# A change to a kernel

A Trainium2 kernel in raw Bass. Each change is traced through the code before it is run; then its result is given, and at the end why.

## The inputs

From the reference program:

~~~python
kernel_name = 'mk_vit_tower_cls_d2_tok_img1024_r4_d69e80'
~~~

The reference program's inputs, by name, type and shape:

~~~text
x: float32 [8, 512, 256, 4]
cls_tok: float32 [1, 1, 256]
L0_tok_weight: float32 [256, 4]
L0_tok_weighted_sum: float32 [256, 256]
L0_attn_sf_w: float32 [256, 256]
L0_attn_sf_b: float32 [256]
L0_attn_mask: float32 [256, 256]
L0_attn_wq: float32 [256, 256]
L0_attn_bq: float32 [256]
L0_attn_wk: float32 [256, 256]
L0_attn_bk: float32 [256]
L0_attn_wv: float32 [256, 256]
L0_attn_bv: float32 [256]
L0_attn_wo: float32 [256, 256]
L0_attn_bo: float32 [256]
L0_attn_ff1_w: float32 [1024, 256]
L0_attn_ff1_b: float32 [1024]
L0_attn_ff2_w: float32 [256, 1024]
L0_attn_ff2_b: float32 [256]
L0_attn_g1: float32 [256]
L0_attn_b1: float32 [256]
L0_attn_g2: float32 [256]
L0_attn_b2: float32 [256]
L0_attn_g3: float32 [256]
L0_attn_b3: float32 [256]
L0_ffn_w_gate: float32 [704, 256]
L0_ffn_w_up: float32 [704, 256]
L0_ffn_w_down: float32 [256, 704]
L1_attn_w_in: float32 [1024, 256]
L1_attn_b_in: float32 [1024]
L1_attn_w_conv: float32 [512, 1, 4]
L1_attn_b_conv: float32 [512]
L1_attn_w_xproj: float32 [32, 512]
L1_attn_w_dt: float32 [16, 512]
L1_attn_b_dt: float32 [16]
L1_attn_w_out: float32 [256, 512]
L1_ffn_W_qkv: float32 [256, 768]
L1_ffn_b_qkv: float32 [768]
L1_ffn_W_gate: float32 [256, 8]
L1_ffn_b_gate: float32 [8]
L1_ffn_W_experts: float32 [8, 256, 256]
L1_ffn_b_experts: float32 [8, 256]
~~~

## The kernel

This version passes the check below. Parts that the changes do not touch are left out, as marked.

~~~python
import concourse.bass as bass
from concourse import mybir
from contextlib import ExitStack
import numpy as np
FP32 = mybir.dt.float32
BF16 = mybir.dt.bfloat16
U32 = mybir.dt.uint32
ALU = mybir.AluOpType
ACT = mybir.ActivationFunctionType
AX = mybir.AxisListType.X
P = 128
B, S, D, DP1 = 8, 512, 256, 4
KD = D // P
NH, HD = 16, 16
# ... lines 15 to 18 left out
E = 8
TB = S // P
NT = 1 + B * TB
# ... lines 22 to 43 left out
def past(eng, sem, value):
    if not isinstance(value, int) or value > 0:
        eng.wait_ge(sem, value)
class Chain:
    def __init__(self, eng, sem, base=0):
        self.eng, self.sem, self.base, self.n = eng, sem, base, 0
    def did(self, ins):
        ins.then_inc(self.sem, 1)
        self.n += 1
    def wait(self):
        self.eng.wait_ge(self.sem, self.base + self.n)
    def link(self, ins):
        self.did(ins)
        self.wait()
class Area:
    def __init__(self, nc, name, owed=(), owes=None):
        self.nc, self.name, self.ctx, self.used, self.owed, self.owes = nc, name, ExitStack(), [], owed, owes
# ... lines 61 to 63 left out
    def sem(self, name):
        self.used.append(self.nc.alloc_semaphore(f"{self.name}_{name}"))
        return self.used[-1]
# ... lines 67 to 78 left out
def col(env, name, k=0):
# ... lines 80 to 83 left out
        self.region, self.sem, self.at, self.loads = region, sem, 0, []
# ... lines 85 to 114 left out
def pass_constants(nc, env, io):
    a = Area(nc, "const", owes=env.owed)
    with a.ctx:
        s_in = a.sem("in")
        s_zero = a.sem("zero")
# ... lines 120 to 140 left out
def pass_tokens(nc, env, io):
    a = Area(nc, "tok", owes=env.owed)
    KT = DP1 * KD
    ps = env.ps
    with a.ctx:
# ... lines 146 to 159 left out
        t1 = a.sb("t1", [P, 4])
        s_w, s_fold, s_bias, s_wr, s_bc = (a.sem(n) for n in ("w", "fold", "bias", "wr", "bc"))
# ... lines 162 to 294 left out
class Norm:
    def __init__(self, nc, env, a):
        self.nc, self.env = nc, env
# ... lines 298 to 305 left out
        nc, env = self.nc, self.env
# ... lines 307 to 313 left out
        nc, env = self.nc, self.env
# ... lines 315 to 318 left out
    def apply(self, dve, src, s, u, s_T):
# ... lines 320 to 322 left out
        self.nc.vector.tensor_scalar(self.z[:, u, :], src, self.mv[:, u, 0:1], self.rs[:, u:u + 1],
                                     ALU.subtract, ALU.mult).then_inc(self.s_z, 1)
QK_W = 4 * P
SLOTS = 6
RUNS = ((0, 3), (3, 2), (5, 1))
HG = 4
NG = NH // HG
HALF = NH // 2
# ... lines 331 to 334 left out
def load_stacks(sp, io, m, b, qs, ks, sem, runs=RUNS):
    for at, n in runs:
        rows = slice(0, 2 * HD * n, 2) if at == 0 else slice(2 * HD * (at - 3) + 1, 2 * HD * (at - 3 + n), 2)
# ... lines 338 to 341 left out
def pass_qkv(nc, env, io):
    a = Area(nc, "qkv", owes=env.owed)
    ps = env.ps
    with a.ctx:
# ... lines 346 to 352 left out
        rest = a.sb("rest", [P, 2, QK_W])
        parts = a.sb("parts", [P, 2, 2, SLOTS, P], BF16)
        ln = Norm(nc, env, a)
        s_rep, s_pb, s_bias, s_fold, s_kbd = (a.sem(n) for n in ("rep", "pb", "bias", "fold", "kbd"))
        s_T, s_zT, s_qk, s_v, s_qkf, s_p0, s_rest, s_p1, s_p2, s_va, s_c, s_cls = (
            a.sem(n) for n in ("T", "zT", "qk", "v", "qkf", "p0", "rest", "p1", "p2", "va", "c", "cls"))
        s_out, s_vout, s_cout = a.sems("out", 2), a.sems("vout", 2), a.sems("cout", 2)
        s_took = a.sem("took")
# ... lines 361 to 364 left out
        s_clsp, c_cls, s_v0p, c_v0, s_diag, s_zero = (a.sem(n) for n in ("clsp", "c_cls", "v0p", "c_v0", "diag", "zero"))
# ... lines 366 to 369 left out
        def _(sp):
# ... lines 371 to 374 left out
            def first_loads(s):
                if s == 8:
                    ahead.load_mask(sp, io)
                    sp.wait_ge(s_diag, 16 * 6)
                    sp.wait_ge(s_zero, 1)
# ... lines 380 to 392 left out
            def class_value_rows():
                sp.wait_ge(env.s_blank, 32)
                sp.wait_ge(s_v0p, 1)
                for c in range(3):
                    for half in range(2):
                        sp.dma_start(io["diag_parts"][c, 0:1, half, :].rearrange("b (h x) -> b h x", h=HALF)[:, :, 0:HD + 1],
                                     v0p[:, c, half * HALF * (HD + 1):(half + 1) * HALF * (HD + 1)]
                                     .rearrange("b (h d) -> b h d", d=HD + 1)).then_inc(s_diag, 16)
            for s, u, n in tiles():
                sp.wait_ge(s_p2, s + 1)
                sp.dma_start(io["qk_parts"][:, :, :, s, :].rearrange("m j p t -> p (m j) t"),
                             parts[:, u, :, :, :].rearrange("p m j t -> p (m j) t")).then_inc(s_out[u], 16)
# ... lines 405 to 420 left out
        def _(pe):
# ... lines 422 to 429 left out
            nc.tensor.matmul(ps[:, 6, 0:D], env.ones[0:1, 0:P], bv, start=False, stop=True).then_inc(s_pb, 1)
# ... lines 431 to 475 left out
        def _(act):
# ... lines 477 to 485 left out
            def take_qk(s, u, n):
# ... lines 487 to 501 left out
                nc.scalar.copy(part_of(parts, u, 0), by_block(qkf[:, u, :])).then_inc(s_p0, 1)
            def take_class(b):
# ... lines 504 to 507 left out
                nc.scalar.activation(cls_p[:, b % 2, 0, :], ps[0:NH, 6 + b % 2, :], ACT.Relu).then_inc(s_cls, 1)
# ... lines 509 to 517 left out
        def _(pool):
# ... lines 519 to 522 left out
            def class_value():
# ... lines 524 to 526 left out
                pool.sem_inc(s_took, 1)
                ch.link(nc.gpsimd.tensor_copy(v0p[:, 0, :], row))
                pool.sem_inc(s_took, 1)
                ch.link(nc.gpsimd.tensor_tensor(v0r[:, :], row, v0p[:, 0, :], ALU.subtract))
                pool.sem_inc(s_took, 1)
                ch.link(nc.gpsimd.tensor_copy(v0p[:, 1, :], v0r[:, :]))
                pool.sem_inc(s_took, 1)
                nc.gpsimd.tensor_tensor(v0p[:, 2, :], v0r[:, :], v0p[:, 1, :], ALU.subtract).then_inc(s_v0p, 1)
                pool.wait_ge(s_v0p, 1)
                pool.sem_inc(s_took, 1)
            nc.gpsimd.memset(ahead.vb[:, :, :], 0.0).then_inc(s_zero, 1)
# ... lines 538 to 546 left out
        def _(dve):
# ... lines 548 to 563 left out
            def split(s, u):
                dve.wait_ge(s_p0, s + 1)
                past(dve, s_p2, s - 1)
                nc.vector.tensor_tensor(by_block(rest[:, u, :]), by_block(qkf[:, u, :]), part_of(parts, u, 0), ALU.subtract).then_inc(s_rest, 1)
                dve.wait_ge(s_rest, s + 1)
                nc.vector.tensor_copy(part_of(parts, u, 1), by_block(rest[:, u, :])).then_inc(s_p1, 1)
# ... lines 570 to 577 left out
            def class_part(b, i):
# ... lines 579 to 584 left out
                if i == 0:
                    nc.vector.tensor_tensor(rest_c, whole, part[:, 0, :], ALU.subtract).then_inc(c_cls, 1)
                elif i == 1:
                    nc.vector.tensor_copy(part[:, 1, :], rest_c).then_inc(c_cls, 1)
                else:
                    nc.vector.tensor_tensor(part[:, 2, :], rest_c, part[:, 1, :], ALU.subtract).then_inc(s_clsp, 1)
# ... lines 591 to 620 left out
    def load_stacks(self, sp, io, b, runs=RUNS):
        load_stacks(sp, io, self.n, b, self.qs, self.ks, self.s_stacks, runs)
    def load_values(self, sp, io, b):
        at, f = self.n * HALF * (HD + 1), HALF * (HD + 1)
# ... lines 625 to 632 left out
        self.first = Half(self.area, 0, self.s_stacks[0], self.s_values[0])
        self.causal = self.area.sb("causal", [P, S])
        self.vb = self.area.sb("vb", [NH * SLOTS, 2, HALF * 2 * HD], BF16)
# ... lines 636 to 639 left out
        for at, n in runs:
# ... lines 641 to 647 left out
        for at, n in RUNS:
# ... lines 649 to 652 left out
def pass_causal(nc, env, io):
    a = Area(nc, "causal", owes=env.owed)
    ps = env.ps
    R = HD * SLOTS
    with a.ctx:
        ahead = env.causal
        halves = [ahead.first, Half(a, 1, ahead.s_stacks[1], ahead.s_values[1])]
        s_stacks, s_values, s_const, causal, vb = ahead.s_stacks, ahead.s_values, ahead.s_const, ahead.causal, ahead.vb
# ... lines 661 to 668 left out
        s_w, s_z0, s_prod, s_c8 = (a.sem(n) for n in ("w", "z0", "prod", "c8"))
# ... lines 670 to 672 left out
        STEPS = NG * TB
# ... lines 674 to 679 left out
        def _(sp):
            halves[1].load_stacks(sp, io, 0)
            halves[1].load_values(sp, io, 0)
            sp.dma_start(v0[:, :], io["v_all"][0, 0:B, :]).then_inc(s_w, 16)
            env.ahead["mlp"].start(sp)
            for b in range(1, B):
                if b >= 2:
                    sp.wait_ge(s_pv, STEPS * (b - 2) + TB * (NG - 1) + 1)
                ahead.load_class(sp, io, b)
                for half in range(2):
                    sp.wait_ge(s_sc[HG - 1], STEPS * (b - 1) + STEPS // 2 * (half + 1))
                    halves[half].load_stacks(sp, io, b)
                    sp.wait_ge(s_pv, STEPS * (b - 1) + STEPS // 2 * (half + 1))
# ... lines 693 to 778 left out
        def _(pool):
            pool.wait_ge(s_const, CONSTS)
            for b in range(0, B):
                for g in range(NG):
                    for kt in range(TB):
                        for j in (0, 2):
                            pool.wait_ge(s_relu[j], STEPS * b + TB * g + kt + 1)
# ... lines 786 to 788 left out
        def _(dve):
# ... lines 790 to 792 left out
            dve.sem_inc(s_prod, 1)
# ... lines 794 to 806 left out
            def divide(b, g):
# ... lines 808 to 815 left out
                nc.vector.tensor_tensor(o.rearrange("p t (j d) -> p t j d", d=HD), sums[:, :, :, 0:HD],
                                        den[:, 1, :, :].rearrange("p t (j a) -> p t j a", a=1)
                                        .to_broadcast([P, TB, HG, HD]), ALU.mult).then_inc(s_o, 1)
# ... lines 819 to 827 left out
            dve.wait_ge(s_w, 16)
# ... lines 829 to 839 left out
        self.ch, self.val, self.spacing = ch, val, spacing
# ... lines 841 to 843 left out
def round_blocks(nc, rows, done):
    for q in rows:
        q.ch.did(nc.vector.tensor_reduce(q.top, q.x_blocks, AX, ALU.max, apply_absolute_value=True))
# ... lines 847 to 867 left out
    for q, sem in zip(rows, done):
        q.ch.wait()
        nc.vector.tensor_tensor(q.val, q.val, q.spacing, ALU.subtract).then_inc(sem, 1)
# ... lines 871 to 876 left out
        self.ch, self.val, self.spacing, self.gap = ch, val, spacing, gap
# ... lines 878 to 883 left out
        q.ch.did(nc.vector.tensor_reduce(q.top, q.x_blocks, AX, ALU.max, apply_absolute_value=True))
# ... lines 885 to 893 left out
    for q, sem in zip(rows, masked):
        q.ch.wait()
        nc.vector.tensor_scalar(q.spacing.bitcast(U32), q.val.bitcast(U32), 0x7F800000, None, ALU.bitwise_and).then_inc(sem, 1)
def snap_blocks(dve, nc, rows, gaps, done):
    for q, (sem, value) in zip(rows, gaps):
        dve.wait_ge(sem, value)
        q.ch.did(nc.vector.scalar_tensor_tensor(q.val, q.gap, MAGIC, q.val, ALU.add, ALU.add))
    for q, sem in zip(rows, done):
        q.ch.wait()
        nc.vector.scalar_tensor_tensor(q.val, q.val, MAGIC, q.gap, ALU.subtract, ALU.subtract).then_inc(sem, 1)
NLINKS = 5
def pass_mlp(nc, env, io):
    a = Area(nc, "mlp", owes=env.owed)
    ps = env.ps
    KF = FF // P
    T_O, T_Z, X2, FA, FB, F2 = range(6)
    with a.ctx:
# ... lines 911 to 924 left out
        s_A, s_oT, s_xb, s_B, s_x2, s_C, s_zT, s_fa, s_fb, s_ra, s_rb, s_F2, s_hx, s_h, c_pool = (
# ... lines 926 to 931 left out
        def _(pe):
# ... lines 933 to 939 left out
            def turn_o(s, u):
# ... lines 941 to 944 left out
                last.then_inc(s_A, 1)
# ... lines 946 to 988 left out
        def _(act):
# ... lines 990 to 996 left out
            for s, u, n in tiles():
                act.wait_ge(s_A, s + 1)
# ... lines 999 to 1067 left out
def pass_fp4(nc, env, io):
    a = Area(nc, "fp4", owed=env.owed)
    ps = env.ps
    GW = I4 // 2
    T_Z, G0, U0, T_H, DN = 0, 1, 3, 5, 7
    with a.ctx:
# ... lines 1074 to 1082 left out
        minus = a.sb("minus", [P, 2])
# ... lines 1084 to 1098 left out
        s_rs, s_z, s_zm, s_hm, s_zg, s_hg, c_rs, s_minus, s_free = (
            a.sem(n) for n in ("rsd", "zn", "zm", "hm", "zg", "hg", "c_rsd", "minus", "free"))
        block = a.block()
        @block.sync
        def _(sp):
# ... lines 1104 to 1109 left out
            for i in range(3):
                sp.dma_start(runs[:, i * n:(i + 1) * n, :], zero.to_broadcast([P, n, BLANK * D])).then_inc(env.s_blank_z, 16)
# ... lines 1112 to 1163 left out
        def _(act):
# ... lines 1165 to 1184 left out
            def gaps_h(s, u):
                act.wait_ge(s_hm, s + 1)
                nc.scalar.activation(hgap[:, u, :], hsp[:, u, :], ACT.Relu, bias=minus[:, 0:1], scale=MAGIC).then_inc(s_hg, 1)
            def gaps_z(s, u):
                act.wait_ge(s_zm, s + 1)
                nc.scalar.activation(zgap[:, u, :], zsp[:, u, :], ACT.Relu, bias=minus[:, 0:1], scale=MAGIC).then_inc(s_zg, 1)
# ... lines 1191 to 1216 left out
        def _(pool):
            def blocks(v):
                return v.rearrange("p (n k) -> p n k", k=BLK)
            def statistics(s, u):
# ... lines 1221 to 1224 left out
                nc.gpsimd.tensor_tensor(nm[:, u:u + 1], ln.mv[:, u, 0:1], minus[:, 1:2], ALU.mult).then_inc(c_rs, 1)
# ... lines 1226 to 1250 left out
        def _(dve):
# ... lines 1252 to 1254 left out
            nc.vector.memset(minus[:, 1:2], -1.0).then_inc(s_minus, 1)
# ... lines 1256 to 1299 left out
def pass_ssm_in(nc, env, io):
    a = Area(nc, "ssm", owes=env.owed)
    ps = env.ps
    X0, Z16, T0, PR = 0, 4, 5, 7
    H = DC - 1
    with a.ctx:
# ... lines 1306 to 1466 left out
        def _(dve):
# ... lines 1468 to 1504 left out
            dve.sem_inc(s_xb0, 1)
# ... lines 1506 to 1523 left out
def pass_experts(nc, env, io):
    a = Area(nc, "moe", owed=env.owed)
    ps = env.ps
# ... lines 1527 to 1530 left out
    NZ, NW, NY, NV, NQ, NS = 10, 2, 10, 4, 3, 6
# ... lines 1532 to 1534 left out
    with a.ctx:
# ... lines 1536 to 1554 left out
        rest = a.sb("rest", [P, 2, QK_W])
        parts = a.sb("parts", [P, NQ, 2, SLOTS, P], BF16)
# ... lines 1557 to 1568 left out
        one = a.sb("one", [1, P], BF16)
# ... lines 1570 to 1573 left out
        after = room.rearrange("p a t -> p (a t)")[0:1, 0:2 * NSLOT * E].rearrange("p (n j e) -> p n j e", n=2, e=E)
# ... lines 1575 to 1594 left out
        s_u, s_e, s_l, s_m, s_a, s_ys, s_y0, s_h0, s_mm, s_h, c_dve = (
            a.sem(n) for n in ("u", "e", "l", "m", "a", "ysc", "y0s", "h0", "mm", "h", "c_dve"))
# ... lines 1597 to 1599 left out
        s_T, s_zT, s_g, s_mx, s_ex, s_qk, s_v, s_p0, s_rest, s_p1, s_p2, s_va = (
            a.sem(n) for n in ("T", "zTs", "gs", "mx", "exs", "qk", "vs", "p0", "rests", "p1", "p2", "va"))
        s_lg, s_chosen, s_count, s_place, s_all, s_n, c_g, c_p, c_n = (
            a.sem(n) for n in ("lgs", "chosens", "count", "places", "all", "n", "c_g", "c_p", "c_n"))
        s_slots, s_dT, s_dz, s_dW, s_dM, s_y, s_fsc, s_fmx, s_ones = (
            a.sem(n) for n in ("slots", "dT", "dz", "dW", "dM", "ys", "fsc", "fmx", "ones"))
# ... lines 1606 to 1623 left out
        def _(sp):
# ... lines 1625 to 1630 left out
            def parts_out(s):
                u = (s - 1) % NQ
                sp.wait_ge(s_p2, s)
                sp.dma_start(io["qk_parts"][:, :, :, s, :].rearrange("m j p t -> p (m j) t"),
                             parts[:, u, :, :, :].rearrange("p m j t -> p (m j) t")).then_inc(s_out[u], 16)
# ... lines 1636 to 1672 left out
        def _(pe):
# ... lines 1674 to 1812 left out
            def first_scores(i):
                heads, unit, h, t = env.heads, i // MAXIMA, i // TB % HALF, i % TB
                if i == MAXIMA:
                    pe.wait_ge(heads.s_load[1], LOADED)
                if i == 0:
                    pe.wait_ge(heads.s_load[0], LOADED)
# ... lines 1819 to 1822 left out
                nc.tensor.matmul(ps[:, MB[i % len(MB)], :], heads.qs[0:HD * SLOTS, unit, h, t * P:(t + 1) * P],
                                 heads.ks[0:HD * SLOTS, unit, h, :], start=True, stop=True).then_inc(s_fsc, 1)
# ... lines 1825 to 1832 left out
        def _(act):
# ... lines 1834 to 1838 left out
            nc.scalar.activation(t[:, EX, :], t[:, ABS, :], ACT.Exp, scale=-1.0).then_inc(s_e, 1)
            act.wait_ge(s_e, 1)
# ... lines 1841 to 1866 left out
            def second_part(s):
                act.wait_ge(s_rest, s)
                nc.scalar.copy(part_of(parts, (s - 1) % NQ, 1), by_block(rest[:, s % 2, :])).then_inc(s_p1, 1)
# ... lines 1870 to 1887 left out
            act.wait_ge(s_mx, 1)
            nc.scalar.activation(ex[:, :, :], ex[:, :, :], ACT.Exp).then_inc(s_ex, 1)
            act.wait_ge(s_slots, 1)
            for j in range(NSLOT):
# ... lines 1892 to 1897 left out
                if j >= 4 and j % 4 == 0 and j // 4 - 1 < 2 * HEAD_PIECES:
                    unit, piece = 1 + (j // 4 - 1) // HEAD_PIECES, (j // 4 - 1) % HEAD_PIECES
# ... lines 1900 to 1905 left out
        def _(pool):
            nc.gpsimd.memset(no[:, :], 0.0)
            def deviation(p):
# ... lines 1909 to 1915 left out
                nc.gpsimd.tensor_tensor(nm[:, u, 0:w], no[:, :].to_broadcast([P, w]), nm[:, u, 0:w], ALU.subtract).then_inc(s_rs, 1)
# ... lines 1917 to 1952 left out
        def _(dve):
# ... lines 1954 to 1966 left out
            nc.vector.tensor_scalar(bias_q[:, :], env.cols[:, a0:a0 + KD], 0.25, None, ALU.mult).then_inc(s_n, 1)
            nc.vector.tensor_copy(tri[:, 0, :], pre.tri)
            nc.vector.tensor_scalar(tri[:, 1, :], pre.tri, -1.0, 1.0, ALU.mult, ALU.add)
            dve.wait_ge(s_n, 1)
# ... lines 1971 to 2081 left out
            def weigh():
                nc.vector.tensor_tensor(ex[:, :, :], top[:, :, :], top[:, :, 0:1].to_broadcast([P, NT, E]), ALU.subtract).then_inc(s_mx, 1)
# ... lines 2084 to 2089 left out
            def turned(j):
# ... lines 2091 to 2137 left out
MAXIMA = 4 * HALF
VW = HALF * (HD + 1)
LOADED = STACKS + 16
PARTS = [(at, n, key) for at, n in RUNS for key in range(2)]
HEAD_PIECES = len(PARTS) + 1
class Heads:
    def __init__(self, env, keep):
        rows = HD * SLOTS + 3
        self.qs = env.o.bitcast(BF16)[0:rows, 0:NT - 1, :].rearrange("p (a h) t -> p a h t", a=4)
        self.ks = env.x.bitcast(BF16)[0:rows, 0:NT - 1, :].rearrange("p (a h) t -> p a h t", a=4)
        early, at = env.early[1], 0
# ... lines 2149 to 2157 left out
        self.s_load, self.s_w = keep.sems("load", 4), keep.sem("heads_w")
    def load(self, sp, io, b, half, buf):
        load_stacks(sp, io, half, b, self.qs[:, buf, :, :], self.ks[:, buf, :, :], self.s_load[buf])
        sp.dma_start(self.v[:, buf, :, :], io["v_all"][bass.ds(1 + TB * b, TB), :, half * VW:(half + 1) * VW]
                     .rearrange("n p f -> p n f")).then_inc(self.s_load[buf], 16)
# ... lines 2163 to 2177 left out
    def load_class(self, sp, io):
        sp.dma_start(self.v0, io["v_all"][0, 0:B, :]).then_inc(self.s_w, 16)
        sp.dma_start(self.own, io["own"][0:HALF, 0:VW].rearrange("h (g d) -> h g d", d=HD + 1)).then_inc(self.s_w, 16)
class Slot:
    def __init__(self, s, i=None):
        self.s, self.i = s, i
    def has(self, k):
        return self.i is not None or 0 <= self.s - k < UNITS
    def follows(self):
        return self.i is not None or self.s >= 3
    def n(self, k):
        return self.s - k if self.i is None else 4 * self.i + (self.s - k)
    def b(self, k):
        return (self.s - k) // 2 if self.i is None else 2 * self.i + (self.s - k) // 2
    def half(self, k):
        return (self.s - k) % 2
    def buf(self, k):
        return (self.s - k) % 4
    def turn(self, k):
        return (self.s - k) // 4 if self.i is None else self.i + (self.s - k) // 4
def slots():
    for s in range(1, UNITS + 2):
        yield Slot(s)
def pass_attend(nc, env, io):
    a = Area(nc, "attend", owes=env.keep.used)
    ps = env.ps
    R = HD * SLOTS
# ... lines 2205 to 2210 stand in the diff
        heads = env.heads
        qs, ks, v, room, v0, own = heads.qs, heads.ks, heads.v, heads.room, heads.v0, heads.own
        s_load, s_w = heads.s_load, heads.s_w
        w = a.sb("w", [P, HG, 2, S])
        vbd = a.sb("vbd", [HALF, B, 2, HALF, HD + 1])
        vb = a.sb("vb", [CR, B, 2, HALF * 2 * HD], BF16)
        v0p = a.sb("v0p", [B, 3, 2 * VW], BF16)
        v0r = a.sb("v0r", [B, 2 * VW])
        prod = a.sb("prod", [P, KD, B])
        own_s = a.sb("own_s", [HALF, 2, B])
        mx = a.sb("mx", [P, TB, HALF])
        mm = a.sb("mm", [P, TB, HALF])
        side = a.sb("side", [P, TB, P])
        nparts = a.sb("nparts", [NR + HALF, 3, S], BF16)
        nrest = a.sb("nrest", [NR + HALF, S])
# ... lines 2226 to 2230 left out
        pT = a.sb("pT", [P, TB, P // HALF, HALF])
        t1 = a.sb("t1", [P, 2, HALF, HD + 1])
        oc = a.sb("oc", [1, HALF, HD])
        rc = a.sb("rc", [1, HALF])
        cls = a.sb("cls", [B, D])
# ... lines 2236 to 2241 stand in the diff
        s_msc, s_mx, s_nm, s_A, s_AT, s_np, s_D1, s_P, s_ps, s_B, s_PT, s_C, s_t2, s_D, s_oc, s_oo = (
            a.sem(n) for n in ("msc", "mxs", "nm", "A", "AT", "np", "D1", "P", "pss", "B", "PT", "C", "t2", "D",
                               "ocs", "oo"))
        s_sc, s_p = (a.sems(n, HG) for n in ("sc", "p"))
        land = env.early[0][:, 0:8 * D].rearrange("p (n d) -> p n d", n=8)
        s_land, s_e, s_e1 = a.sems("land", 8), a.sem("e"), a.sem("e1")
        s_pv, s_ctxs, s_t, s_n, s_o, c_max, c_cls, c_div, s_cw, s_took, s_zero, s_cls, s_out, c_parts = (
            a.sem(n) for n in ("pv", "ctxs", "t", "n", "os", "c_max", "c_cls", "c_div", "cws", "took", "zero",
# ... lines 2250 to 2255 stand in the diff
                sp.wait_ge(s_o, NG * b + NG)
                sp.sem_inc(s_took, 1)
                sp.dma_start(io["out"][bass.ds(b, 1), 1:S + 1, :].rearrange("a (t p) d -> p (a t) d", p=P),
# ... lines 2259 to 2264 stand in the diff
                sp.wait_ge(s_v0p, 1)
                for c in range(3):
# ... lines 2267 to 2288 stand in the diff
                    sp.wait_ge(s_np, x.n(1) + 1)
                    past(sp, s_pv, STEPS * (x.n(1) - 1))
                    sp.sem_inc(s_took, 1)
# ... lines 2292 to 2298 stand in the diff
                    heads.load(sp, io, x.b(-2), x.half(2), x.buf(2))
                if x.has(1):
                    sp.wait_ge(s_oc, x.n(1) + 1)
                    sp.sem_inc(s_took, 1)
# ... lines 2303 to 2313 left out
        def _(pe):
            pe.wait_ge(s_prod, 1)
            for half in range(2):
                for m in range(KD):
                    last = nc.tensor.matmul(ps[0:HALF, MISC, half * B:(half + 1) * B],
# ... lines 2319 to 2321 left out
            def max_scores(x, h, t):
# ... lines 2323 to 2325 left out
                done = MAXIMA * (x.n(0) - 2)
                past(pe, s_mx, done + i - RING + 1 if i >= RING else [done + n for n in (-1, 0, -2)][i])
# ... lines 2328 to 2330 left out
            def scores(x, k, j):
# ... lines 2332 to 2335 left out
                if i >= RING:
                    pe.wait_ge(s_p[(i - RING) % HG], STEPS * x.n(2) + (i - RING) // HG + 1)
                else:
                    past(pe, s_p[(2, 3, 1)[i]], STEPS * x.n(2))
                nc.tensor.matmul(ps[:, SC + i % RING, :], ks[:, x.buf(2), HG * g + j, kt * P:(kt + 1) * P],
                                 qs[:, x.buf(2), HG * g + j, :], start=True, stop=True).then_inc(s_sc[j], 1)
            def class_values(n, b, half, k):
# ... lines 2343 to 2349 stand in the diff
                    nc.tensor.matmul(ps[:, CTX, :], vb[:, b, half, 2 * HD * HG * g:2 * HD * HG * (g + 1)],
                                     cwp[:, half, :], start=True, stop=False, skip_group_check=True)
            def values(n, half, buf, k):
                g, kt = k // TB, k % TB
                for j in range(HG):
                    pe.wait_ge(s_p[j], STEPS * n + k + 1)
# ... lines 2356 to 2360 left out
            def turn(group, parity, before, count):
                pe.wait_ge(s_ctxs, group + 1)
                past(pe, before, count)
                for t in range(TB):
                    last = nc.tensor.transpose(ps[:, MISC, t * P:(t + 1) * P], ctx[:, parity, t * P:(t + 1) * P],
                                               env.ident[:, :])
                last.then_inc(s_t, 1)
# ... lines 2368 to 2374 stand in the diff
                        last = nc.tensor.transpose(ps[:, MISC, t * P:(t + 1) * P], side[:, t, :], env.ident[:, :])
                    last.then_inc(s_A, 1)
                if k == 2 and x.follows():
                    turn(2 * x.n(2) - 1, 1, *((s_AT, c + 1) if x.has(1) else (s_oc, UNITS)))
                if k == 4 and x.has(1):
                    pe.wait_ge(s_P, c + 1)
                    past(pe, s_n, 2 * x.n(2))
                    pe.sem_inc(s_took, 1)
                    for t in range(TB):
                        last = nc.tensor.transpose(ps[:, MISC, t * HALF:(t + 1) * HALF], pc[:, t * P:(t + 1) * P],
                                                   env.ident[0:HALF, 0:HALF])
                    last.then_inc(s_B, 1)
                if k == 5 and x.has(1):
                    pe.wait_ge(s_PT, c + 1)
                    pe.sem_inc(s_took, 1)
                    for t in range(TB):
                        last = nc.tensor.matmul(ps[:, MISC, 0:VW], pT[:, t, :, :].rearrange("p a h -> p (a h)"), v[:, x.buf(1), t, :],
                                                start=(t == 0), stop=(t == TB - 1))
# ... lines 2393 to 2406 stand in the diff
                        if j == (2 if k % TB == 1 else 1):
                            side_work(x, k)
                        if j == 3:
                            if k and x.has(2):
                                values(x.n(2), x.half(2), x.buf(2), k - 1)
                            if k == 0 and x.follows():
                                values(x.n(3), x.half(3), x.buf(3), STEPS - 1)
                        if x.s > 1 and x.has(0):
                            max_scores(x, k, j)
                        if x.has(2):
                            scores(x, k, j)
            end = Slot(UNITS - 1)
            values(end.n(0), end.half(0), end.buf(0), STEPS - 1)
            turn(2 * UNITS - 1, 1, s_n, 2 * UNITS - 1)
        @block.scalar
        def _(act):
            def take(group, parity):
                act.wait_ge(s_pv, TB * (group + 1))
                past(act, s_t, group - 1)
                nc.scalar.copy(ctx[:, parity, :], ps[:, CTX, :]).then_inc(s_ctxs, 1)
# ... lines 2427 to 2435 stand in the diff
                    past(act, s_cwp, c)
                    nc.scalar.activation(cw[:, :], turned[0:CR, :], ACT.Exp)
                    nc.scalar.activation(cwp[:, u, :], turned[0:CR, :], ACT.Exp).then_inc(s_cw, 1)
                if k == 3 and x.has(1):
                    act.wait_ge(s_D1, c + 1)
                    past(act, s_B, c)
                    past(act, s_t2, c)
                    nc.scalar.activation(m1[:, 3:4], own_s[:, u, bass.ds(x.b(1), 1)], ACT.Exp, bias=m1[:, 2:3])\
                        .then_inc(s_ps, 1)
                    nc.scalar.activation(pc[:, :], turned[KR:KR + HALF, :], ACT.Exp, bias=m1[:, 2:3]).then_inc(s_P, 1)
# ... lines 2446 to 2448 left out
            for x in slots():
                c, u = x.n(1), x.half(1)
                for k in range(STEPS):
                    kt = k % TB
                    if x.has(2):
                        q = STEPS * x.n(2) + k
# ... lines 2455 to 2474 left out
        def _(pool):
            def add(group, parity, b, g):
                pool.wait_ge(s_n, group + 1)
                pool.wait_ge(s_e, TB * (b + 1))
                pool.sem_inc(s_took, 1)
# ... lines 2480 to 2482 left out
            def parts(x):
                c = x.n(1)
                ch = Chain(pool, c_parts, 3 * c)
                pool.wait_ge(s_AT, c + 1)
                if x.i is not None or c >= 1:
                    pool.wait_ge(s_nmd[1 - x.half(1)], 48 * (x.b(2) + 1))
                past(pool, s_o, 2 * x.n(2) - 1)
                pool.sem_inc(s_took, 1)
                minus = turned[SPLIT, :]
                rest, p = nrest[SPLIT, :], [nparts[SPLIT, i, :] for i in range(3)]
                ch.link(nc.gpsimd.tensor_copy(p[0], minus))
                ch.link(nc.gpsimd.tensor_tensor(rest, minus, p[0], ALU.subtract))
                pool.sem_inc(s_took, 1)
                ch.link(nc.gpsimd.tensor_copy(p[1], rest))
                nc.gpsimd.tensor_tensor(p[2], rest, p[1], ALU.subtract).then_inc(s_np, 1)
                pool.wait_ge(s_np, c + 1)
                pool.sem_inc(s_took, 1)
            def class_weights(x):
                c, u = x.n(1), x.half(1)
                ch = Chain(pool, c_cw, 3 * c)
                pool.wait_ge(s_cw, c + 1)
                pool.sem_inc(s_took, 1)
                ch.link(nc.gpsimd.tensor_tensor(cw[:, :], cw[:, :], cwp[:, u, :], ALU.subtract))
                pool.sem_inc(s_took, 1)
                ch.link(nc.gpsimd.tensor_copy(cwp[32:64, u, :], cw[32:64, :]))
                pool.sem_inc(s_took, 1)
                ch.link(nc.gpsimd.tensor_copy(cw1[64:CR, :], cw[64:CR, :]))
                pool.sem_inc(s_took, 1)
                nc.gpsimd.tensor_tensor(cwp[64:CR, u, :], cw[64:CR, :], cw1[64:CR, :], ALU.subtract).then_inc(s_cwp, 1)
                pool.wait_ge(s_cwp, c + 1)
                pool.sem_inc(s_took, 1)
            ORDER = list(range(1, NT)) + [0]
            def fetch(i):
                s = ORDER[i]
                past(pool, s_e, i - 3)
                for j in range(2):
                    at = 2 * (i % 4) + j
                    nc.gpsimd.indirect_dma_start(land[:, at, :], None, io["sorted"],
                                                 bass.IndirectOffsetOnAxis(ap=env.pos[:, s, j:j + 1], axis=0))\
                        .then_inc(s_land[at], 16)
            def combine(i):
                s, at = ORDER[i], 2 * (i % 4)
                ch = Chain(pool, s_e1, 2 * i)
                for j in range(2):
                    pool.wait_ge(s_land[at + j], 16 * (i // 4 + 1))
                pool.sem_inc(s_took, 1)
                ch.link(nc.gpsimd.tensor_tensor(land[:, at:at + 2, :], land[:, at:at + 2, :],
                                                env.gates[:, s, :].rearrange("p (j a) -> p j a", a=1).to_broadcast([P, 2, D]),
                                                ALU.mult))
                pool.sem_inc(s_took, 1)
                ch.link(nc.gpsimd.tensor_tensor(env.h[:, s, :], env.h[:, s, :], land[:, at, :], ALU.add))
                pool.sem_inc(s_took, 1)
                nc.gpsimd.tensor_tensor(env.h[:, s, :], env.h[:, s, :], land[:, at + 1, :], ALU.add).then_inc(s_e, 1)
            ch = Chain(pool, c_v0)
            pool.wait_ge(s_w, 32)
            pool.sem_inc(s_took, 1)
            ch.link(nc.gpsimd.tensor_copy(v0p[:, 0, :], v0))
            pool.sem_inc(s_took, 1)
            ch.link(nc.gpsimd.tensor_tensor(v0r[:, :], v0, v0p[:, 0, :], ALU.subtract))
            pool.sem_inc(s_took, 1)
            ch.link(nc.gpsimd.tensor_copy(v0p[:, 1, :], v0r[:, :]))
            pool.sem_inc(s_took, 1)
# ... lines 2545 to 2600 stand in the diff
                dve.wait_ge(s_AT, c + 1)
                past(dve, s_P, c)
                nc.vector.tensor_reduce(m1[:, 2:3], wide[KR:KR + HALF, :], AX, ALU.max, negate=True).then_inc(s_D1, 1)
            def class_own(x):
                c, u = x.n(1), x.half(1)
                ch = Chain(dve, c_cls, CL * c)
                dve.wait_ge(s_C, c + 1)
                dve.wait_ge(s_ps, c + 1)
                past(dve, s_D, c)
# ... lines 2610 to 2616 stand in the diff
                c = x.n(1)
                ch = Chain(dve, c_cls, CL * c + 1)
                dve.wait_ge(s_D, c + 1)
                past(dve, s_oo, 16 * c)
                row = ps[0:1, MISC, 0:VW].rearrange("p (h d) -> p h d", d=HD + 1)
                ch.link(nc.vector.reciprocal(rc[:, :], row[:, :, HD:HD + 1].rearrange("p h a -> p (h a)")))
                nc.vector.tensor_tensor(oc[:, :, :], row[:, :, 0:HD],
                                        rc[:, :].rearrange("p (h a) -> p h a", a=1).to_broadcast([1, HALF, HD]),
                                        ALU.mult).then_inc(s_oc, 1)
            def divide(group, parity):
                dve.wait_ge(s_t, group + 1)
                past(dve, s_o, group - 1)
                sums = ps[:, MISC, :].rearrange("p (t j d) -> p t j d", j=HG, d=2 * HD)
                nc.vector.reciprocal(den[:, :, :], sums[:, :, :, HD:HD + 1].rearrange("p t j d -> p t (j d)")).then_inc(c_div, 1)
                dve.wait_ge(c_div, group + 1)
# ... lines 2632 to 2658 stand in the diff
            hs = env.h[:, 1 + TB * (B - 1):NT, HG * HD * (NG - 1):D]
            nc.vector.tensor_tensor(hs, hs, o[:, 1, :, :], ALU.add).then_inc(s_o, 1)
            dve.wait_ge(s_clsin, 16)
            dve.wait_ge(s_e, NT)
# ... lines 2663 to 2666 left out
def build(nc, io):
    keep = Area(nc, "keep")
    with keep.ctx:
        env = Lasting()
        env.keep, env.owed = keep, []
        env.h = keep.sb("h", [P, NT, D])
        env.x = keep.sb("x", [P, NT, D])
        env.o = keep.sb("o", [P, NT, D])
        env.ident = keep.sb("ident", [P, P])
        env.cols = keep.sb("cols", [P, NCOLS])
        env.ones = keep.sb("ones", [P, P])
        env.mhalf = keep.sb("mhalf", [P, 1])
        env.eps = keep.sb("eps", [P, 1])
        env.qk0 = keep.sb("qk0", [P, 4, B])
        env.kbd = keep.sb("kbd", [P, KD, NH])
        env.head_mask = keep.sb("head_mask", [P, KD, NH])
        env.gap = keep.sb("gap", [P, 1])
        env.ps = keep.ctx.enter_context(nc.psum_tensor("ps", [P, 8, 512], FP32))
        env.gap_pool = keep.sb("gap_pool", [P, 1])
        env.first_mx = keep.sb("first_mx", [P, 2, TB, HALF])
# ... lines 2687 to 2690 left out
        env.take_wait_dve, env.take_wait_pool = take_wait_dve, take_wait_pool
        env.early = [keep.sb("early0", [P, 6400]), keep.sb("early1", [P, 5400])]
        env.ahead = {}
# ... lines 2694 to 2711 left out
        at = w.at
# ... lines 2713 to 2717 left out
        at = w.at
        env.pos = env.early[0][:, at:at + 2 * NT].bitcast(U32).rearrange("p (s j) -> p s j", j=2)
        env.gates = env.early[0][:, at + 2 * NT:at + 4 * NT].rearrange("p (s j) -> p s j", j=2)
        env.heads = Heads(env, keep)
        env.cs = env.early[1][:, env.heads.end:env.heads.end + (NT - 1) * GC].rearrange("p (n c) -> p n c", c=GC)
        env.s_blank, env.s_blank_z, env.s_last, env.s_late = (
            keep.sem(n) for n in ("blank", "blank_z", "last", "late"))
        env.planes = env.x.rearrange("p n d -> p (n d)")[:, BLANK * D:BLANK * D + 5 * SEQ].rearrange("p (n t) -> p n t", n=5)
# ... lines 2726 to 2796 left out
    arrays, io = {}, {}
# ... lines 2798 to 2800 left out
        io[name] = nc.dram_tensor(f"in_{name}", a.shape, _mybir.dt.from_np(a.dtype), kind="ExternalInput").ap()
# ... lines 2802 to 2806 left out
def scratch(nc, io):
# ... lines 2808 to 2811 left out
    io["diag"] = nc.dram_tensor("diag", (B, 2, HALF * (HALF + 1) * (HD + 1)), FP32, kind="Internal").ap()
# ... lines 2813 to 2815 left out
~~~

## The check

Each version is built for the chip and then run in the instruction-level simulator with its race detector on. The run must end, and the outputs must be finite and agree with the reference within bounds. A version can fail by a data race, a semaphore race, a deadlock, NaN or inf, wrong values, a read of memory that it has not written, or a refusal by the build. The simulator fills memory that was never written with NaN and refuses most reads of bytes that still belong to an earlier tile.

## Change 1, to the kernel above

~~~diff
--- before.py
+++ after.py
@@ -2205,6 +2205,7 @@
     CR, KR, NR = 72, 96, 104
     SPLIT = slice(KR, NR + HALF)
     GROUPS = ((0, 3), (32, 2), (64, 1))
+    COPIES, PART = KR // HALF, HALF // 2
     RING = 3
     SC, MX, CTX, MISC = 0, RING, 2 * RING, 2 * RING + 1
     with a.ctx:
@@ -2236,6 +2237,7 @@
         ctx, turned, wide = room[:, 0:2, :], room[:, 2, :], heads.wide
         den = a.sb("den", [P, TB, HG])
         o = a.sb("o", [P, 2, TB, HG * HD])
+        s_vbd, s_dparts = a.sem("vbds"), a.sem("dparts")
         s_prod, s_self, s_vb, s_diag, s_clsin, s_v0p, c_v0, s_cwp, c_cw = (
             a.sem(n) for n in ("prods", "self", "vbs", "diag", "clsin", "v0ps", "c_v0", "cwps", "c_cw"))
         s_nmd, s_owns = a.sems("nmd", 2), a.sem("owns")
@@ -2250,6 +2252,8 @@
                                "cls", "out", "c_parts"))
         block = a.block()
         STEPS = 2 * TB
+        def lumps(unit):
+            return min(unit, 2) + 2 * max(unit - 2, 0)
         @block.sync
         def _(sp):
             def store(b):
@@ -2259,6 +2263,7 @@
                              env.h[:, bass.ds(1 + TB * b, TB), :]).then_inc(s_out, 16)
             def class_rows():
                 sp.wait_ge(env.s_blank, 32)
+                sp.wait_ge(s_w, 32)
                 for half in range(2):
                     sp.dma_start(io["diag"][:, half, :].rearrange("b (h x) -> b h x", h=HALF)[:, :, 0:HD + 1],
                                  v0[:, half * VW:(half + 1) * VW].rearrange("b (h d) -> b h d", d=HD + 1)).then_inc(s_diag, 16)
@@ -2267,22 +2272,22 @@
                     for half in range(2):
                         sp.dma_start(io["diag_parts"][c, :, half, :].rearrange("b (h x) -> b h x", h=HALF)[:, :, 0:HD + 1],
                                      v0p[:, c, half * VW:(half + 1) * VW].rearrange("b (h d) -> b h d", d=HD + 1))\
-                            .then_inc(s_diag, 16)
+                            .then_inc(s_dparts, 16)
             def class_tables():
-                sp.wait_ge(s_diag, 128)
+                sp.wait_ge(s_diag, 32)
+                sp.dma_start(vbd[:, :, :, :, :].rearrange("h b a g d -> h (b a) (g d)"),
+                             io["diag"][:, :, 0:HALF * VW].rearrange("b a (h x) -> h (b a) x", h=HALF)).then_inc(s_vbd, 16)
+                sp.wait_ge(s_dparts, 96)
                 sp.wait_ge(s_zero, 1)
                 for at, n in GROUPS:
                     for c in range(n):
                         sp.dma_start(vb[at + HALF * c:at + HALF * (c + 1), :, :, :].rearrange("h b a x -> h (b a) x"),
                                      io["diag_parts"][c, :, :, 0:HALF * HALF * 2 * HD]
                                      .rearrange("b a (h x) -> h (b a) x", h=HALF)).then_inc(s_vb, 16)
-                sp.dma_start(vbd[:, :, :, :, :].rearrange("h b a g d -> h (b a) (g d)"),
-                             io["diag"][:, :, 0:HALF * VW].rearrange("b a (h x) -> h (b a) x", h=HALF)).then_inc(s_vb, 16)
-            sp.wait_ge(s_w, 32)
             sp.wait_ge(env.s_last, 16 * LAST_BLOCKS)
             sp.wait_ge(env.s_late, 16 * LATE_BLOCKS)
             class_rows()
-            heads.load(sp, io, 1, 1, 3)
+            class_tables()
             for x in slots():
                 if x.has(1):
                     u = x.half(1)
@@ -2292,7 +2297,7 @@
                     for c in range(3):
                         sp.dma_start(qs[R + c:R + c + 1, x.buf(1), :, :], nparts[NR:NR + HALF, c, :]).then_inc(s_nmd[u], 16)
                     if x.s == 1:
-                        class_tables()
+                        heads.load(sp, io, 1, 1, 3)
                 if x.has(2) and (x.i is not None or x.s + 2 < UNITS):
                     sp.wait_ge(s_pv, STEPS * (x.n(2) + 1))
                     sp.sem_inc(s_took, 1)
@@ -2343,7 +2348,7 @@
                 g, kt = k // TB, k % TB
                 if kt == 0:
                     if n == 0 and g == 0:
-                        pe.wait_ge(s_vb, 112)
+                        pe.wait_ge(s_vb, 96)
                     if g == 0:
                         pe.wait_ge(s_cwp, n + 1)
                     past(pe, s_ctxs, 2 * n + g)
@@ -2368,7 +2373,7 @@
             def side_work(x, k):
                 c = x.n(1)
                 if k == 1 and x.has(1):
-                    pe.wait_ge(s_nm, c + 1)
+                    pe.wait_ge(s_nm, lumps(c + 1))
                     past(pe, s_oc, c)
                     past(pe, s_n, 2 * x.n(2) - 1)
                     for t in range(TB):
@@ -2393,14 +2398,18 @@
                     last.then_inc(s_C, 1)
                 if k == 6 and x.has(2):
                     turn(2 * x.n(2), 0, *((s_t2, c + 1) if x.has(1) else (s_n, 2 * x.n(2))))
-                if k == 7 and x.has(1):
-                    pe.wait_ge(s_t2, c + 1)
-                    past(pe, s_n, 2 * x.n(2) + 1)
-                    pe.sem_inc(s_took, 1)
-                    nc.tensor.matmul(ps[:, MISC, 0:VW], env.ones[:, :], t1[:, 1, :, :].rearrange("h g d -> h (g d)"),
-                                     start=True, stop=True).then_inc(s_D, 1)
+                if k == 7 and x.s > 1 and x.has(1):
+                    class_sum(c)
+            def class_sum(c):
+                pe.wait_ge(s_t2, c + 1)
+                past(pe, s_n, 2 * c - 1)
+                pe.sem_inc(s_took, 1)
+                nc.tensor.matmul(ps[:, MISC, 0:VW], env.ones[:, :], t1[:, 1, :, :].rearrange("h g d -> h (g d)"),
+                                 start=True, stop=True).then_inc(s_D, 1)
             for x in slots():
                 for k in range(STEPS):
+                    if x.s == 2 and k == 1:
+                        class_sum(0)
                     for j in range(HG):
                         if j == 1 and k and x.has(2):
                             class_values(x.n(2), x.b(2), x.half(2), k - 1)
@@ -2427,9 +2436,11 @@
             def class_work(x, k):
                 c, u = x.n(1), x.half(1)
                 if k == 1 and x.has(1):
-                    act.wait_ge(s_A, c + 1)
                     past(act, s_D1, c)
                     nc.scalar.copy(wide[KR:KR + HALF, S:S + 1], own_s[:, u, bass.ds(x.b(1), 1)])
+                    act.wait_ge(s_A, c + 1)
+                    past(act, s_np, c)
+                    past(act, s_cw, c)
                     nc.scalar.copy(turned, ps[:, MISC, :]).then_inc(s_AT, 1)
                 if k == 2 and x.has(1):
                     act.wait_ge(s_AT, c + 1)
@@ -2545,56 +2556,66 @@
             nc.gpsimd.tensor_tensor(v0p[:, 2, :], v0r[:, :], v0p[:, 1, :], ALU.subtract).then_inc(s_v0p, 1)
             pool.wait_ge(s_v0p, 1)
             pool.sem_inc(s_took, 1)
+            nc.gpsimd.memset(vb[:, :, :, :].rearrange("r b a x -> r (b a x)").bitcast(FP32), 0.0).then_inc(s_zero, 1)
+            pool.wait_ge(s_zero, 1)
+            pool.sem_inc(s_took, 1)
             pool.wait_ge(env.s_last, 16 * LAST_BLOCKS)
             pool.wait_ge(env.s_late, 16 * LATE_BLOCKS)
             for x in slots():
                 if x.has(1):
-                    parts(x)
-                    if x.s == 1:
-                        nc.gpsimd.memset(vb[:, :, :, :], 0.0).then_inc(s_zero, 1)
-                        pool.wait_ge(s_zero, 1)
-                        pool.sem_inc(s_took, 1)
+                    if x.s > 1:
+                        parts(x)
                     class_weights(x)
-                owed = [i for i in ((0, 1, 2, 3) if x.s == 1 else (2 * x.s, 2 * x.s + 1)) if i < NT]
-                for i in owed:
-                    fetch(i)
+                for i in (0, 1, 2, 3) if x.s == 1 else (2 * x.s, 2 * x.s + 1):
+                    if i < NT:
+                        fetch(i)
                 if x.follows():
                     add(2 * x.n(2) - 1, 1, x.b(3), 2 * x.half(3) + 1)
-                for i in owed:
+                for i in (2 * x.s - 2, 2 * x.s - 1):
+                    if i >= NT:
+                        continue
                     if x.follows():
                         pool.wait_ge(s_o, 2 * x.n(2))
                     past(pool, s_e, i)
                     pool.sem_inc(s_took, 1)
                     combine(i)
-                pool.wait_ge(s_e, min(2 * x.s + 2, NT))
+                pool.wait_ge(s_e, min(2 * x.s, NT))
                 pool.sem_inc(s_took, 1)
                 if x.has(2):
                     add(2 * x.n(2), 0, x.b(2), 2 * x.half(2))
         @block.vector
         def _(dve):
-            nc.vector.memset(side[:, :, :], 0.0)
-            nc.vector.memset(t1[:, 1, :, :], 0.0)
-            nc.vector.memset(pT[:, :, :, :], 0.0)
             nc.vector.tensor_tensor(prod[:, :, :], env.qk0[:, 0:2, :], env.qk0[:, 2:4, :], ALU.mult).then_inc(s_prod, 1)
+            nc.vector.memset(side[:, :, NR + HALF:P], 0.0)
             dve.wait_ge(s_self, 1)
             nc.vector.tensor_copy(own_s[:, :, :].rearrange("h a b -> h (a b)"), ps[0:HALF, MISC, 0:2 * B]).then_inc(s_owns, 1)
-            def largest(x, mx):
+            def largest(x, mx, first, n):
                 unit = x.n(0)
-                past(dve, s_mx, MAXIMA * (unit - 1))
+                past(dve, s_mx, MAXIMA * (unit - 2) + (first + n) * TB)
                 past(dve, s_A, unit)
                 rows = bass.ds(TB * x.b(0), TB)
-                at = E + x.half(0) * HALF
+                heads = slice(first, first + n)
+                at = E + x.half(0) * HALF + first
                 env.take_wait_dve()
-                nc.vector.tensor_tensor(mm[:, :, :], mx[:, :, :], env.cs[:, rows, at:at + HALF], ALU.max).then_inc(c_max, 1)
-                dve.wait_ge(c_max, unit + 1)
+                nc.vector.tensor_tensor(mm[:, :, heads], mx[:, :, heads], env.cs[:, rows, at:at + n], ALU.max).then_inc(c_max, 1)
+                dve.wait_ge(c_max, lumps(unit) + (1 if first else 0) + 1)
                 env.take_wait_dve()
-                for r, n in GROUPS:
-                    nc.vector.tensor_tensor(
-                        side[:, :, r:r + HALF * n].rearrange("p t (a h) -> p t a h", a=n),
-                        env.cs[:, rows, at:at + HALF].rearrange("p t (a h) -> p t a h", a=1).to_broadcast([P, TB, n, HALF]),
-                        mm[:, :, :].rearrange("p t (a h) -> p t a h", a=1).to_broadcast([P, TB, n, HALF]), ALU.subtract)
-                nc.vector.tensor_scalar(side[:, :, NR:NR + HALF], mm[:, :, :], -1.0, None, ALU.mult)
-                nc.vector.tensor_copy(side[:, :, KR:KR + HALF], env.cs[:, rows, NH + at:NH + at + HALF]).then_inc(s_nm, 1)
+                nc.vector.tensor_tensor(
+                    side[:, :, 0:KR].rearrange("p t (a h) -> p t a h", h=HALF)[:, :, :, heads],
+                    env.cs[:, rows, at:at + n].rearrange("p t (a h) -> p t a h", a=1).to_broadcast([P, TB, COPIES, n]),
+                    mm[:, :, heads].rearrange("p t (a h) -> p t a h", a=1).to_broadcast([P, TB, COPIES, n]), ALU.subtract)
+                nc.vector.tensor_scalar(side[:, :, NR + first:NR + first + n], mm[:, :, heads], -1.0, None, ALU.mult)
+                nc.vector.tensor_copy(side[:, :, KR + first:KR + first + n], env.cs[:, rows, NH + at:NH + at + n])\
+                    .then_inc(s_nm, 1)
+            def first_parts():
+                dve.wait_ge(s_AT, 1)
+                minus, rest = turned[SPLIT, :], nrest[SPLIT, :]
+                p = [nparts[SPLIT, i, :] for i in range(3)]
+                ch = Chain(dve, c_parts)
+                ch.link(nc.vector.tensor_copy(p[0], minus))
+                ch.link(nc.vector.tensor_tensor(rest, minus, p[0], ALU.subtract))
+                ch.link(nc.vector.tensor_copy(p[1], rest))
+                nc.vector.tensor_tensor(p[2], rest, p[1], ALU.subtract).then_inc(s_np, 1)
             CL = 1 + 1
             def class_max(x):
                 c = x.n(1)
@@ -2610,7 +2631,7 @@
                 ch.link(nc.vector.tensor_tensor(t1[0:HALF, 0, :, :], ps[0:HALF, MISC, 0:VW].rearrange("p (h d) -> p h d", d=HD + 1),
                                                 own[:, :, :], ALU.mult))
                 if c == 0:
-                    dve.wait_ge(s_vb, 112)
+                    dve.wait_ge(s_vbd, 16)
                 nc.vector.scalar_tensor_tensor(t1[0:HALF, 1, :, :], vbd[:, x.b(1), u, :, :], m1[:, 3:4], t1[0:HALF, 0, :, :],
                                                ALU.mult, ALU.add).then_inc(s_t2, 1)
             def class_divide(x):
@@ -2632,27 +2653,35 @@
                 nc.vector.tensor_tensor(o[:, parity, :, :].rearrange("p t (j d) -> p t j d", d=HD), sums[:, :, :, 0:HD],
                                         den[:, :, :].rearrange("p t (j a) -> p t j a", a=1)
                                         .to_broadcast([P, TB, HG, HD]), ALU.mult).then_inc(s_n, 1)
-            largest(Slot(0), env.first_mx[:, 0, :, :])
+            largest(Slot(0), env.first_mx[:, 0, :, :], 0, HALF)
+            nc.vector.memset(t1[:, 1, :, :], 0.0)
+            nc.vector.memset(pT[:, :, :, :], 0.0)
             for x in slots():
                 for k in range(STEPS):
+                    if x.s == 2 and k == 1:
+                        class_divide(Slot(1))
                     for t in range(TB):
                         if t == 1 and k == 2 and x.has(1):
                             class_max(x)
+                            if x.s == 1:
+                                first_parts()
                         if t == 1 and k == 3 and x.follows():
                             divide(2 * x.n(2) - 1, 1)
                         if t == 3 and k == 5 and x.has(1):
                             class_own(x)
                         if t == 3 and k == 6 and x.has(2):
                             divide(2 * x.n(2), 0)
-                        if t == 3 and k == 7 and x.has(1):
+                        if t == 3 and k == 7 and x.s > 1 and x.has(1):
                             class_divide(x)
                         at = TB * k + t
                         if x.s > 1 and x.has(0):
                             dve.wait_ge(s_msc, MAXIMA * (x.n(0) - 2) + TB * k + t + 1)
                             nc.vector.tensor_reduce(mx[:, t, k:k + 1], ps[:, MX + (at + 1) % RING, :], AX, ALU.max)\
                                 .then_inc(s_mx, 1)
-                if x.has(0):
-                    largest(x, mx if x.s > 1 else env.first_mx[:, 1, :, :])
+                    if x.s > 1 and x.has(0) and k in (PART, STEPS - 1):
+                        largest(x, mx, k // (STEPS - 1) * PART, PART)
+                if x.s == 1:
+                    largest(x, env.first_mx[:, 1, :, :], 0, HALF)
             divide(2 * UNITS - 1, 1)
             dve.wait_ge(s_n, 2 * UNITS)
             dve.wait_ge(s_o, 2 * UNITS - 1)
~~~

### Trace

1. The hunks in order.
- Adds `COPIES, PART = KR // HALF, HALF // 2`, that is 12 and 4.
- Adds semaphores `s_vbd` and `s_dparts`.
- Adds `lumps(unit)`.
- SP: the `s_w` wait moves into `class_rows`; `diag_parts` DMAs count on `s_dparts`; the `vbd` load counts on `s_vbd`; `class_tables` runs before the slots, and the load of unit 3 moves behind the first `nparts` DMAs.
- PE: `s_vb` 96 instead of 112, `s_nm` wait by `lumps`, and the first class sum moves to slot 2, k = 1.
- ACT: the `own_s` copy precedes the `s_A` wait; waits on `s_np` and `s_cw` are added.
- Pool: earlier `vb` memset through an FP32 view, no `parts` in slot 1, combines lag fetches by a slot.
- DVE: smaller `side` memset, moved `t1`/`pT` memsets, `largest` by head range, new `first_parts`, first `class_divide` in slot 2, `s_vbd` wait.

2. SP counts. The two `diag` DMAs give 32, matching `sp.wait_ge(s_diag, 32)`. The `diag_parts` DMAs are 3 × 2, giving 96, matching `s_dparts`. GROUPS issues 3 + 2 + 1 = 6 loads, giving `s_vb` 96, and `vbd` gives 16. Each wait is the full count of every DMA on its semaphore, so no partial completion can meet it, which is the condition the Trainium skill's DMA page sets. `v0` is read after `s_w` 32, and `v0p` after `s_v0p`. Closed.

3. Can the early `class_tables` hang? SP needs `s_zero`. Pool gives it after `s_w`, the v0 split and the memset, before any slot work; SP issues no slot work that Pool needs for it. The later `s_last` waits concern earlier DMAs. Closed.

4. `lumps`: units 0, 1, 2, 3 give 0, 1, 2, 4. DVE increments `s_nm` once for units 0 and 1, twice afterwards. PE waits `lumps(c + 1)`: 1, 2, 4, ..., the end of unit c each time. `c_max`: unit 0 waits 1, unit 1 waits 2, unit 2 waits 3 and 4, unit 3 waits 5 and 6. All exact.

5. `largest` ranges. At k = 4, `4 // 7 * 4` is 0, heads 0:4, whose maxima were written at k = 0..3; the wait for unit 2 is 0 + 4·4 = 16. At k = 7, first = 4 and the wait is 32. For the last unit 15 the waits are 432 and 448, the final being 32·14. `past(dve, s_A, unit)` at slot 2, k = 4 needs `s_A` 2, produced by PE at slot 2, k = 1. No cycle, and the transpose has read the old `side`.

6. Is all of `side` written? Columns 0:96 by 12 copies of eight, 96:104 by the `KR` copy, 104:112 by the `-1.0` product, 112:128 by memset. With half ranges, both halves together cover each eight. The four-dimensional views have P, 4, 12, n, the same rank as before. Rows 24:32 and 48:64 now hold c − m instead of zero. They are at most 0, so `Exp` is finite, and `vb` has zero there from the memset; their product adds zero. The used rows carry the same values as before.

7. The memset view: `vb` is 72 rows of 8·2·256 = 4096 bf16, contiguous, so 2048 FP32 words of zero give the same bytes. Legal in SBUF on Pool. The DMAs wait for `s_zero`.

8. Does that memset hit bytes an older DMA still reads? It now precedes `pool.wait_ge(env.s_last, ...)`. `vb` is in the new area; the source buffers of the blocks counted by `s_last` and `s_late` are in lines left out. `v0p` and `v0r` are also written before that wait, though at other addresses. The printed lines do not decide this, so it stays a risk, not a finding.

9. `first_parts` on DVE: partitions 96:112 in all operands, same start quadrant. It waits `s_AT` 1. Each dependent step is linked: `c_parts` 1, 2, 3, then `s_np` 1. Pool's next chain starts at base 3·1 = 3 after `s_AT` 2; ACT reaches that only after `past(act, s_np, c)` with c = 1. DVE increments are therefore ordered before Pool's. Pool also waits `s_nmd[0]` 48 before overwriting `nparts`.

10. First class sum. DVE slot 1 gives `s_t2` 1 after `s_vbd`. PE does `class_sum(0)` at slot 2, k = 1, before j = 0, while MISC last held `C`, already read. `side_work` at j = 2 waits `s_oc` 1. DVE reaches `class_divide(Slot(1))` after its k = 0 maxima, all issued by PE in k = 0. `past(pe, s_n, 2 * c - 1)` equals the old `2 * x.n(2) + 1`. `c_cls` runs own 1, divide 2, own 3, as the bases require. SP waits for `s_oc` 1 in slot 1, but it has already sent unit 0's `nparts` rows and unit 3. Unit 2's load is requested outside the slots in the left-out head pieces. No printed cycle.

11. `t1` and `pT` memsets come after `s_nm` 1. ACT's later chain passes `s_D1`, from `class_max` behind those memsets on DVE; PE reads `t1` after `s_t2`. Closed.

12. ACT's `own_s` read for c = 0 used to follow `s_A`, hence `s_nm`, hence DVE's copy. It now precedes that wait. DVE's copy does `.then_inc(s_owns, 1)`; is there a waiter? None is printed. ACT lines before its slot loop (2446 to 2448) and inside it (2455 to 2474) are left out. An increment kept on this instruction points to a wait, but the line cannot be quoted. If ACT has none, this is a data race at slot 1. `wide` itself is guarded by `past(act, s_D1, c)` on reuse, and the new waits close `turned` reuse.

13. Pool's combines: slot 1 fetches 0..3 and combines 0, 1; slot 2 fetches 4, 5, needing `s_e` 1 and 2, then combines 2, 3, so `add` for batch 0 finds `s_e` 4. Slot 4 reaches 8 for batch 1. Slot 16 fetches 32 and reaches 32; slot 17 combines 32, reaching NT = 33. The last DVE add waits for `s_o` 31, after `s_e` 32. Each land slot is refilled only after its combine.

14. Weighing: counts, coverage and order close throughout the printed lines. The riskiest new accesses are ACT's early `own_s` read, which rests on an unseen `s_owns` wait, and the early `vb` memset. The mixed-engine `c_parts` chain is closed by `past(act, s_np, c)`. The forecast is a pass, with a data race as the remaining possibility.

Verdict before the run: it passes the check (chance of passing: 66 in 100).

### Result

The version failed with a data race.

~~~text
RaceCondition: Serialization hazard (Pool instruction with Q7 core 6 reading SBUF partitions 96-111 then Pool instruction with Q7 core 0 reading SBUF partitions 96-111): the earlier instruction completes at semaphore $178 >= 16 and engine Pool has only waited for $178 >= 0 when the current instruction issues; two Q7 cores both reading, or both writing, the same 16 SBUF partitions at the same time can corrupt data and hang the Pool engine (seen on trn2 hardware). Make the Pool engine wait for the earlier instruction's completion before it issues the current one.
Earlier instruction:
I-30509 :  PL DMACopy out=[dt.float32@keep_early0_set+1024:[[6400, 128], [1, 256]]] in=[dt.float32@sorted_set:[[256, 44160], [1, 256]], dt.uint32@keep_early0_set+6232:[[6400, 128], [1, 1]], R[Pool_last_index_30507]] queue=qPoolDynamic mode=Copy oob_is_err=True cce_op=AluOpType.bypass single_packet=False ant_dge_precooked=False  update:S[attend_land4]+=16
Current instruction:
I-30547 :  PL TensorCopy out=[dt.bfloat16@attend_nparts_set+147456:[[1536, 16], [1, 512]]] in=[dt.float32@keep_early1_set+521600:[[5400, 16], [1, 512]]]  update:S[attend_c_parts]++1
~~~

## Trying a fix

The earlier instruction is `indirect_dma_start` in `fetch`; `attend_land4` is `s_land[4]`, used when `i % 4` is 2. Its Q7 core 6 reads the `env.pos` offsets on partitions 96-111. The current one is the first `tensor_copy` of `parts`: `SPLIT` starts at partition 96, so core 0 reads those partitions. Slot 1 fetches 0..3, but the changed loop combines only 0 and 1, so slot 2 enters `parts` with the `s_land` counts of 2 and 3 unwaited; before, every fetch was combined in its slot. Each later slot repeats this with `2 * x.s - 2` and `2 * x.s - 1`. `class_weights` has the same exposure at starts 32 and 64. Pool must wait for those four landings before `parts`, which covers both helpers and keeps the lagging combines.

~~~diff
--- before.py
+++ after.py
@@ -2565,4 +2565,7 @@
                 if x.has(1):
                     if x.s > 1:
+                        for i in (2 * x.s - 2, 2 * x.s - 1):
+                            for j in range(2):
+                                pool.wait_ge(s_land[2 * (i % 4) + j], 16 * (i // 4 + 1))
                         parts(x)
                     class_weights(x)
~~~

In slots 2 to 16 the waits name exactly the two fetches left over, at most 30 and 31, all issued a slot earlier, so none can wait for a later fetch. Each count is the full one `combine` uses, and the next increment of each semaphore is issued only after it. `parts` already has a `sem_inc` before its first compute instruction. The remaining risk is a second fault behind this one, such as ACT's early `own_s` read or the mixed `c_parts` chain. Chance of passing: 82 in 100.

The patched version passed the check.

The run confirms the cause: with the four waits before `parts`, the race is gone and no second fault shows. It does not show what a chip would do, where the patched version was not run. The patch cures the fault. It gives up the overlap of the four leftover gathers with the next slot's `parts` and `class_weights`; they still overlap the rest of the slot that fetches them. The lagging combines stay.

## Why change 1 failed

The rule comes from the message: two Q7 cores must not both read, or both write, the same 16 SBUF partitions at once. A gather counts as such a reader until its full completion has been awaited, so a Pool compute instruction whose start partition makes another core read partitions that the gather's cores read needs that wait first.

Before the change, `combine` supplied it by accident of placement. The loop over `owed` combined each fetch in its own slot, so both landings were awaited before the next `parts`. A chip could be harmed by corrupted data or a hung Pool engine.

The trace in hindsight. Step 13 stopped short, though its counts hold. It counted `s_e` and closed with "Each land slot is refilled only after its combine". That covers reuse of the `land` bytes, but not what Pool issues while a gather is still in flight.

Step 9 named partitions 96:112 for DVE's `first_parts` and had Pool's own chain, which uses the same `SPLIT` rows, follow after `s_AT` 2. It asked only about the order of the two chains and the reuse of `nparts`. Setting the fetches that step 13 leaves open beside that chain would have raised the question of which cores read those rows.

Step 14's statement that order closes throughout the printed lines is therefore false.

Step 12 raised a possible race on `own_s`, and step 8 a risk in the early `vb` memset. The patched version keeps both and passed, so the check bears out neither.

To carry over. When a change defers the wait for a Pool-issued indirect DMA, list every Pool compute instruction issued before the new wait and compare which Q7 core reads, and which writes, each group of 16 partitions, counting from each operand's start partition.
